# A change to a kernel

A Trainium2 kernel in raw Bass. Each change is traced through the code before it is run; then its result is given, and at the end why.

## The inputs

From the reference program:

~~~python
kernel_name = 'mk_decoder_preln_d1_seqx_r4_e0f460'
~~~

The reference program's inputs, by name, type and shape:

~~~text
x: float32 [16, 256, 512]
ctx_2048: float32 [16, 256, 512]
L0_attn_q_w: float32 [512, 512]
L0_attn_q_b: float32 [512]
L0_attn_k_w: float32 [512, 512]
L0_attn_k_b: float32 [512]
L0_attn_v_w: float32 [512, 512]
L0_attn_v_b: float32 [512]
L0_attn_o_w: float32 [512, 512]
L0_attn_o_b: float32 [512]
L0_xattn_ssm_kernel: float32 [32, 512]
L0_xattn_D: float32 [32]
L0_ffn_w_gate_up: float32 [2816, 512]
L0_ffn_w_down: float32 [512, 1408]
~~~

## The kernel

This version passes the check below. Parts that the changes do not touch are left out, as marked.

~~~python
from contextlib import ExitStack
import concourse.bass as bass
from concourse import mybir
F32 = mybir.dt.float32
F32R = mybir.dt.float32r
F16 = mybir.dt.float16
BF16 = mybir.dt.bfloat16
ALU = mybir.AluOpType
ACT = mybir.ActivationFunctionType
AX_X = mybir.AxisListType.X
P = 128
B, S, D = 16, 256, 512
TT, DT = S // P, D // P
H, HD = 16, 32
# ... lines 15 to 21 left out
LT = D // P
# ... lines 23 to 27 left out
TAPS = D + P
I_FF = 1408
CH = [(0, 512), (512, 512), (1024, 384)]
IT = I_FF // P
QMAX, EPS_Q = 127.0, 1e-8
FAR = 3.0e38
UP = 64.0
MAGIC = 1.5 * 2.0 ** 23
def reached(eng, sem, value):
    if not isinstance(value, int) or value > 0:
        eng.wait_ge(sem, value)
def shifted(tile, n, d0, nd):
# ... lines 40 to 43 left out
    return bass.AP(ap.tensor, ap.offset + d0 * HB, dims)
def alone(eng, sem):
    eng.wait_ge(sem, 1)
# ... lines 47 to 50 left out
JOBS0 = ([("X", m, 0, 0, 0) for m in range(TT)] + [("QK", m, 0, 0, 0) for m in range(DT)]
         + [("V", m, 0, 0, 0) for m in range(TT)] + [("X", m, 1, 0, 0) for m in range(TT)]
         + [("V", m, 1, 0, 0) for m in range(TT)])
# ... lines 54 to 56 left out
def round_jobs(i):
    return [j for j in ROUND if not isinstance(i, int) or 0 <= i + j[2] < B and (i, j[0]) != (0, "V")]
def count_before(i, size):
    if isinstance(i, int):
# ... lines 61 to 66 left out
def first_bank(i):
    return jobs_before(i if isinstance(i, int) else LOOP0) % G
def x_before(i):
    n_o = 2 if not isinstance(i, int) or i > 1 else 0
    return jobs_before(i) - n_o
def decoder(nc, x, ctxr, kerpad, dvec, wqT, wkT, wvT, woT, bq, bk, bv, bo, w1, w2, eye, anti, mask, out):
    x1d = nc.dram_tensor("x_after_attention", (B, S, D), F32, kind="Internal").ap()
    kvd = nc.dram_tensor("kv_pairs", (NQ, P, 2 * PM * PAIRS * HB), F16, kind="Internal").ap()
    tapd = nc.dram_tensor("taps", (NH, 2, TAPS), F16, kind="Internal").ap()
    with ExitStack() as top:
        eye_f = top.enter_context(nc.sbuf_tensor("eye_f", [P, P], F32))
        eye_b = top.enter_context(nc.sbuf_tensor("eye_b", [P, P], BF16))
        w_raw = [top.enter_context(nc.sbuf_tensor(f"w_raw{p}", [P, DT, D], F32)) for p in range(2)]
        with ExitStack() as ctx:
            attention(nc, ctx, x, wqT, wkT, wvT, woT, bq, bk, bv, bo, w1, eye, mask, x1d, eye_f, eye_b, w_raw,
                      ctxr, kerpad, dvec, kvd, tapd)
        with ExitStack() as ctx:
            mixer(nc, ctx, x1d, kvd, tapd, w1, w2, out, eye_f, eye_b, w_raw)
def attention(nc, ctx, x, wqT, wkT, wvT, woT, bq, bk, bv, bo, w1, eye, mask, x1d, eye_f, eye_b, w_raw,
              ctxr, kerpad, dvec, kvd, tapd):
    sb = lambda n, s, d: ctx.enter_context(nc.sbuf_tensor(n, s, d))
    ps = lambda n, s, d: ctx.enter_context(nc.psum_tensor(n, s, d))
    sem = lambda n: ctx.enter_context(nc.semaphore(n))
    w_hi = [sb(f"w{n}_hi", [P, DT, D], F16) for n in "qkvo"]
    w_lo = [sb(f"w{n}_lo", [P, DT, D], F16) for n in "qkvo"]
    mask_f = sb("mask_f", [P, S], F32)
    masked = [sb(f"masked{p}", [P, PCOL], F32) for p in range(2)]
    bq_s, bk_s = sb("bq_s", [P, DT], F32), sb("bk_s", [P, DT], F32)
    bv_b, bo_b = sb("bv_b", [P, D], F32), sb("bo_b", [P, D], F32)
    half_neg = sb("half_neg", [P, TT], F32)
# ... lines 97 to 104 stand in the diff
    mv = sb("mv", [P, TT, 2], F32)
    var_e = sb("var_e", [P, TT], F32)
    rstd = sb("rstd", [P, TT], F32)
    xT_hi = [sb(f"xT_hi{p}", [P, DT, S], F16) for p in range(2)]
    xT_lo = [sb(f"xT_lo{p}", [P, DT, S], F16) for p in range(2)]
    q_hi, q_lo = sb("q_hi", [P, DT, S], F16), sb("q_lo", [P, DT, S], F16)
    k_hi, k_lo = sb("k_hi", [P, DT, S], F16), sb("k_lo", [P, DT, S], F16)
    q_st = [sb(f"q_st{p}", [3 * HD, HPT, DT, S], F16) for p in range(2)]
    k_st = [sb(f"k_st{p}", [3 * HD, HPT, DT, S], F16) for p in range(2)]
    v_hi = [sb(f"v_hi{p}", [P, TT, H, VP], F16) for p in range(2)]
    v_lo = [sb(f"v_lo{p}", [P, TT, H, VP], F16) for p in range(2)]
    negmax = sb("negmax", [P, 2, TT], F32)
# ... lines 117 to 119 left out
    rsum = sb("rsum", [P, 2, TT, HPT], F32)
    att = [sb(f"att{p}", [P, TT, D], F32) for p in range(2)]
    aT_hi = sb("aT_hi", [P, TT, DT, P], F16)
    aT_lo = sb("aT_lo", [P, TT, DT, P], F16)
# ... lines 124 to 142 left out
    x_loaded = sem("x_loaded")
# ... lines 144 to 147 left out
    rstd_done = sem("rstd_done")
    raw_stats = sem("raw_stats")
    xn_done = sem("xn_done")
# ... lines 151 to 171 left out
        sem(n) for n in ("taps_in", "taps_made", "taps_high", "taps_low", "taps_stored"))
    has = lambda jobs, name: any(j[0] == name for j in jobs)
    his = lambda jobs, k: sum(j[0] != "O" for j in jobs[:k])
    SMALLS = [(bq_raw[:], bq), (bk_s[:], bk), (mask_f[:, S - P:], mask), (bv_b[:], bv.broadcast_to([P, D])), (bo_b[:], bo.broadcast_to([P, D]))]
    SMALL = len(SMALLS)
    def stack_parts(p):
        for j in range(HPT):
            rows = slice(HD * j, HD * j + HD)
            for r, (q, k) in enumerate(((q_hi, k_hi), (q_hi, k_lo), (q_lo, k_hi))):
                yield q_st[p][HD * r:HD * r + HD, j], q[rows]
                yield k_st[p][HD * r:HD * r + HD, j], k[rows]
    with nc.Block() as block:
        @block.sync
        def _(sp):
# ... lines 186 to 192 stand in the diff
            def stack(i, p, before):
                alone(sp, started)
                sp.wait_ge(g_free, before)
                for dst, src in stack_parts(p):
                    sp.dma_start(dst, src).then_inc(stacked, 16)
            def residual(i):
                sp.dma_start(x_res[:], x[bass.ds(i, 1)].rearrange("a (t p) d -> p (a t) d", p=P)).then_inc(res_loaded, 16)
            def store(i, done):
                alone(sp, started)
                sp.wait_ge(g_free, done)
                sp.dma_start(x1d[bass.ds(i, 1)].rearrange("a (t p) d -> p (a t) d", p=P), x_out[:]).then_inc(x_stored, 16)
            def load_ctx(i, k):
                alone(sp, started)
                reached(sp, kv_made, i * 4 + k - 1)
                sp.dma_start(c_in[k % 2][:], ctxr[bass.ds(i * 2 + k // 2, 1), :, PM * (k % 2):PM * (k % 2) + PM, :]
                             .rearrange("h p m c -> p (h m) c")).then_inc(ctx_in[k % 2], 16)
            def store_pairs(i, k):
                alone(sp, started)
                sp.wait_ge(kv_low, i * 4 + k + 1)
                sp.dma_start(kvd[bass.ds(i * 4 + k, 1)].rearrange("q p c -> p (q c)"),
# ... lines 213 to 220 left out
            sp.dma_start(tap_f[:, 0:D], kerpad[:, 0, :]).then_inc(taps_in, 16)
            sp.dma_start(tap_f[:, D:D + P - 1], kerpad[:, P - 1, D - P + 1:D]).then_inc(taps_in, 16)
# ... lines 223 to 226 left out
            def body(i, p):
                jobs = round_jobs(i)
                first, last = isinstance(i, int) and i == 0, isinstance(i, int) and i == B - 1
# ... lines 230 to 253 left out
            for g in range(2):
                sp.dma_start(w_raw[g][:], w1[g * DT * P:(g + 1) * DT * P].rearrange("(t p) d -> p t d", p=P)).then_inc(ahead_in, 16)
# ... lines 256 to 269 left out
        def _(pool):
# ... lines 271 to 274 left out
            def norm(i):
                pool.wait_ge(stats_done, i + 1)
                nc.gpsimd.tensor_tensor(var_e[:], mv[:, :, 1], eps[:], ALU.add).then_inc(var_done, 1)
                pool.wait_ge(var_done, i + 1)
                nc.gpsimd.tensor_tensor(rstd[:], var_e[:], half_neg[:], ALU.pow).then_inc(rstd_done, 1)
            def value_bias(i, p, g):
                pool.wait_ge(att_done, i * HPT + g + 1)
                a = att[p][:, :, g * P:(g + 1) * P]
                nc.gpsimd.tensor_tensor(a, a, bv_b[:, None, g * P:(g + 1) * P].broadcast_to([P, TT, P]),
                                        ALU.add).then_inc(attb_done, 1)
            def pairs(i, k):
# ... lines 286 to 288 left out
                nc.gpsimd.tensor_tensor(f[:, :, 0:4 * w].rearrange("p m (d c) -> p m d c", d=4),
                                        c[:, :, None, 0:w].broadcast_to([P, PM, 4, w]), shifted(c, PM, 0, 4), ALU.mult)
                nc.gpsimd.tensor_tensor(f[:, :, 4 * w:], c[:, :, 0:w // 2], c[:, :, w // 2:w], ALU.mult).then_inc(kv_made, 1)
# ... lines 292 to 301 left out
            def body(i, p):
                jobs = round_jobs(i)
                first = isinstance(i, int) and i == 0
                if has(jobs, "O"):
                    value_bias(i - 1, 1 - p, HPT - 1)
                    pool.wait_ge(res_loaded, i * 16)
                    nc.gpsimd.tensor_tensor(x_res[:], x_res[:], bo_b[:, None, :].broadcast_to([P, TT, D]),
# ... lines 309 to 333 left out
            nc.gpsimd.tensor_tensor(x_res[:], x_res[:], bo_b[:, None, :].broadcast_to([P, TT, D]),
                                    ALU.add).then_inc(res_biased, 1)
        @block.tensor
        def _(pe):
# ... lines 338 to 347 left out
            def job(i, p, n, k, jobs, step, bank, x_done):
# ... lines 349 to 351 left out
                if name == "X":
                    pe.wait_ge(xn_done, (i + off) * TT + m + 1)
                    for t in range(DT):
                        mm = nc.tensor.transpose(bank[:, t * P:(t + 1) * P], x_n[:, m, t * P:(t + 1) * P], eye_f[:])
# ... lines 356 to 386 left out
            def scores(hn, h, p):
                reached(pe, max_done, hn - 1)
# ... lines 389 to 393 left out
            def turn(hn, h):
                pe.wait_ge(exp_done, hn + 1)
                reached(pe, plo_done, hn - 1)
# ... lines 397 to 399 left out
            def values(hn, h, gn, p):
                pe.wait_ge(plo_done, hn + 1)
# ... lines 402 to 414 left out
            for k, j in enumerate(JOBS0):
# ... lines 416 to 419 left out
                job(0, 0, k, k, JOBS0, 0, g_ps[k % G], TT)
            pe.wait_ge(w_split, 4)
            pe.wait_ge(small_done, 1)
            def body(i, p):
                jobs, n0, bank0 = round_jobs(i), jobs_before(i), first_bank(i)
                first = isinstance(i, int) and i == 0
                pe.wait_ge(stacked, (i + 1) * (24 * 16))
                for s in range(H):
                    hn = i * H + s
                    scores(hn, s, p)
                    if s >= 2 or not first:
                        turn(hn - 2, (s - 2) % H)
# ... lines 432 to 438 left out
                    if s >= 3 or not first:
                        values(hn - 3, (s - 3) % H, i * HPT + (s - 3) // HPT, p if s >= 3 else 1 - p)
# ... lines 441 to 447 left out
            for s in (H, H + 1, H + 2):
                hn = (B - 1) * H + s
                if s < H + 2:
                    turn(hn - 2, s - 2)
                values(hn - 3, s - 3, (B - 1) * HPT + (s - 3) // HPT, 1)
# ... lines 453 to 456 left out
        def _(act):
            def high(i, p, n, job, bank):
# ... lines 459 to 463 left out
                if name == "X":
                    ins = nc.scalar.copy(xT_hi[q][:, :, m * P:(m + 1) * P], bank[:].rearrange("p (t c) -> p t c", t=DT))
                if name == "A":
                    ins = nc.scalar.copy(aT_hi[:, m], bank[:].rearrange("p (t c) -> p t c", t=DT))
                if name == "QK":
                    if m == 0:
                        reached(act, stacked, (i + off) * (24 * 16))
                    nc.scalar.activation(q_hi[:, m, :], bank[:, 0:S], ACT.Identity, bias=bq_s[:, m:m + 1])
                    ins = nc.scalar.activation(k_hi[:, m, :], bank[:, S:2 * S], ACT.Identity, bias=bk_s[:, m:m + 1])
                if name == "V":
                    ins = nc.scalar.copy(v_hi[q][:, m, :, 0:HD], bank[:].rearrange("p (h c) -> p h c", h=H))
                ins.then_inc(g_hi, 1)
            def exps(hn, h):
                act.wait_ge(max_done, hn + 1)
                reached(act, t_full, hn - 1)
                for t, (at, w) in enumerate(((0, P), (P, S))):
                    ins = nc.scalar.activation(prob[h % 2][:, at:at + w], masked[h % 2][:, at:at + w], ACT.Exp,
                                               bias=negmax[:, h % 2, t:t + 1], scale=-1.0)
                ins.then_inc(exp_done, 1)
            def prob_high(hn, h):
                act.wait_ge(t_full, hn + 1)
                reached(act, pv_done, hn - 1)
# ... lines 486 to 490 left out
            def weights_high(n):
# ... lines 492 to 494 left out
                else:
                    nc.scalar.activation(w_hi[n][:], raw[n], ACT.Copy, scale=UP).then_inc(w_hi_done, 1)
# ... lines 497 to 505 left out
            for k, j in enumerate(JOBS0):
                if k == TT:
# ... lines 508 to 512 left out
            def body(i, p):
                jobs, n0, bank0 = round_jobs(i), jobs_before(i), first_bank(i)
                for s in range(H + 1):
                    hn = i * H + s
# ... lines 517 to 519 left out
                    if s < H:
                        if s >= 2 or not (isinstance(i, int) and i == 0):
                            prob_high(hn - 2, (s - 2) % H)
                        exps(hn, s)
                    if s == PAIRS_HIGH[3] and not (isinstance(i, int) and i == 0):
# ... lines 525 to 535 left out
            for s in (H, H + 1):
                prob_high((B - 1) * H + s - 2, s - 2)
# ... lines 538 to 542 left out
        def _(dve):
            def low(i, p, n, job, bank, h):
                name, m, off, _, _ = job
                q = (p + off) % 2
                if name == "O":
# ... lines 548 to 550 left out
                    nc.vector.scalar_tensor_tensor(out=x_out[:, m, :], in0=bank[:], scalar=1.0 / UP, in1=x_res[:, m, :],
                                                   op0=ALU.mult, op1=ALU.add).then_inc(g_free, 1)
                    return
                dve.wait_ge(g_hi, h + 1)
                if name == "X":
                    ins = nc.vector.tensor_tensor(xT_lo[q][:, :, m * P:(m + 1) * P], bank[:].rearrange("p (t c) -> p t c", t=DT),
                                                  xT_hi[q][:, :, m * P:(m + 1) * P], ALU.subtract)
                if name == "A":
                    ins = nc.vector.tensor_tensor(aT_lo[:, m], bank[:].rearrange("p (t c) -> p t c", t=DT),
                                                  aT_hi[:, m], ALU.subtract)
                if name == "QK":
                    nc.vector.scalar_tensor_tensor(out=q_lo[:, m, :], in0=bank[:, 0:S], scalar=bq_s[:, m:m + 1],
                                                   in1=q_hi[:, m, :], op0=ALU.add, op1=ALU.subtract)
                    ins = nc.vector.scalar_tensor_tensor(out=k_lo[:, m, :], in0=bank[:, S:2 * S], scalar=bk_s[:, m:m + 1],
                                                         in1=k_hi[:, m, :], op0=ALU.add, op1=ALU.subtract)
                if name == "V":
                    ins = nc.vector.tensor_tensor(v_lo[q][:, m, :, 0:HD], bank[:].rearrange("p (h c) -> p h c", h=H),
                                                  v_hi[q][:, m, :, 0:HD], ALU.subtract)
                ins.then_inc(g_free, 1)
# ... lines 570 to 576 stand in the diff
                for t in range(TT):
                    ins = nc.vector.bn_aggr(mv[:, t, :], stats[:, t, :])
                ins.then_inc(stats_done, 1)
            def normalise(i, after):
                dve.wait_ge(rstd_done, i + 1)
                reached(dve, g_full, after)
                for t in range(TT):
                    nc.vector.tensor_scalar(x_n[:, t, :], x_in[:, t, :], mv[:, t, 0:1], rstd[:, t:t + 1],
                                            ALU.subtract, ALU.mult).then_inc(xn_done, 1)
            def maxima(hn, h):
                for count in (hn + 1, hn - 1):
                    if not isinstance(count, int):
                        dve.lower_val(count)
                alone(dve, small_done)
                dve.wait_ge(s_full, hn + 1)
                reached(dve, exp_done, hn - 1)
                for t, (at, w) in enumerate(((0, P), (P, S))):
                    ins = nc.vector.tensor_tensor_reduce(masked[h % 2][:, at:at + w], s_ps[h % 2][:, at:at + w], mask_f[:, S - w:S],
                                                         -1.0, FAR, ALU.add, ALU.min, negmax[:, h % 2, t:t + 1])
                ins.then_inc(max_done, 1)
            def prob_low(hn, h):
                dve.wait_ge(phi_done, hn + 1)
                nc.vector.tensor_tensor(pT_lo[h % 2][:], t_ps[h % 2][:, 0:PCOL], pT_hi[h % 2][:],
                                        ALU.subtract).then_inc(plo_done, 1)
            def divide(gn, g, p):
                dve.wait_ge(pv_done, (gn + 1) * HPT)
                o = o_ps[:, 0:TT * HPT * VW].rearrange("p (t h c) -> p t h c", t=TT, h=HPT)
# ... lines 604 to 606 left out
                for t in range(TT):
                    ins = nc.vector.tensor_tensor(
                        att[p][:, t, g * P:(g + 1) * P].rearrange("p (h c) -> p h c", h=HPT), o[:, t, :, 0:HD],
                        rsum[:, g % 2, t, :].unsqueeze(2).broadcast_to([P, HPT, HD]), ALU.mult)
                ins.then_inc(att_done, 1)
            def weights_low(n):
                dve.wait_ge(w_hi_done, n + 1)
                if n < 2:
                    nc.vector.tensor_tensor(w_lo[n][:], raw[n], w_hi[n][:], ALU.subtract).then_inc(w_split, 1)
                else:
# ... lines 617 to 622 stand in the diff
            dve.wait_ge(w_in[0], 16)
            nc.vector.tensor_scalar(raw[0], raw[0], SCALE, None, ALU.mult).then_inc(wq_scaled, 1)
            normalise(0, 0)
            weights_low(0)
            weights_low(1)
            dve.wait_ge(small_done, 1)
            for k, j in enumerate(JOBS0):
                if k == TT:
                    row_stats(1)
                    normalise(1, TT)
                    weights_low(2)
                low(0, 0, k, j, g_ps[k % G], k)
            weights_low(3)
            def body(i, p):
                jobs, n0, h0, bank0 = round_jobs(i), jobs_before(i), hi_before(i), first_bank(i)
# ... lines 638 to 648 stand in the diff
                    if s < H and (s >= 2 or not first):
                        prob_low(hn - 2, (s - 2) % H)
                    if s == 8 and has(jobs, "X"):
                        row_stats(i + 2)
                    if s == 10 and has(jobs, "X"):
                        normalise(i + 2, x_before(i))
            for i in range(LOOP0):
                body(i, i % 2)
# ... lines 657 to 661 left out
            for s in (H, H + 1):
                prob_low((B - 1) * H + s - 2, s - 2)
# ... lines 664 to 666 left out
                low(B, 0, n0 + k, j, g_ps[(n0 + k) % G], h0 + his(JOBS_END, k))
def mixer(nc, ctx, x1d, kvd, tapd, w1, w2, out, eye_f, eye_b, w_raw):
    sb = lambda n, s, d: ctx.enter_context(nc.sbuf_tensor(n, s, d))
    ps = lambda n, s, d: ctx.enter_context(nc.psum_tensor(n, s, d))
    sem = lambda n: ctx.enter_context(nc.semaphore(n))
    OT1, OT2 = w1.shape[0] // P, w2.shape[0] // P
    w1T = sb("w1T", [P, DT, 2 * I_FF], BF16)
    w2T = sb("w2T", [P, IT, D], BF16)
# ... lines 675 to 682 stand in the diff
    x_r = sb("x_r", [P, D], F32)
    kv = [sb(f"kv{p}", [P, 2, 2, PM, PAIRS * HB], F16) for p in range(2)]
    toep = [sb(f"toep{p}", [P, 2, D], F16) for p in range(2)]
    started = sem("started")
# ... lines 687 to 704 stand in the diff
        alone(sp, started)
        reached(sp, xq_done, h - 1)
        for half in range(2):
            sp.dma_start(x_ln[p][half * 64:half * 64 + 64, :], tokens(x1d, h, half)).then_inc(ln_loaded[p], 16)
    def load_conv(sp, h, p):
        alone(sp, started)
        reached(sp, y_full, (h - 1) * LT)
        taps = tapd[bass.ds(h, 1)]
        windows = bass.AP(taps.tensor, taps.offset, [[1, P], [TAPS, 2], [1, D]])
        sp.dma_start(toep[p][:], windows).then_inc(toep_loaded[p], 16)
        alone(sp, started)
        sp.dma_start(kv[p][:].rearrange("p g a m c -> p g (a m c)"),
                     kvd[bass.ds(h * 2, 2)].rearrange("g p c -> p g c")).then_inc(kv_loaded[p], 16)
    def load_res(sp, h):
        alone(sp, started)
        reached(sp, x2_done, h)
        for half in range(2):
            sp.dma_start(x_r[half * 64:half * 64 + 64, :], tokens(x1d, h, half)).then_inc(res_in, 16)
    def first_loads(sp):
        sp.sem_inc(started, 1)
        load_prep(sp, 0, 0)
# ... lines 726 to 735 stand in the diff
    tree4 = sb("tree4", [P, 2, 4 * HJ * HB], F32)
    tree2 = sb("tree2", [P, 2, 2 * HJ * HB], F32)
# ... lines 738 to 744 stand in the diff
    amax, vmax, v_rec, x_mul = (sb(n, [P, 1], F32) for n in ("amax", "vmax", "v_rec", "x_mul"))
    sx = [sb(f"sx{p}", [P, 1], F32) for p in range(2)]
    xiT = sb("xiT", [P, DT, P], BF16)
    gate = sb("gate", [P, I_FF], F32)
    silu = sb("silu", [P, I_FF], F32)
    up = sb("up", [P, I_FF], F32)
    hid = sb("hid", [P, I_FF], F32)
    hid_t = sb("hid_t", [P, I_FF], F32)
# ... lines 753 to 760 stand in the diff
    y_out = sb("y_out", [P, D], F32)
    y_ps = [ps(f"y_ps{p}", [P, 2, 512], F32) for p in range(2)]
    f_ps = [ps(f"f_ps{p}", [P, 512], F32) for p in range(2)]
    a_ps = ps("a_ps", [P, 512], F32)
    b_ps = ps("b_ps", [P, 1024], BF16)
    TURN = [(f_ps[1][:].bitcast(BF16), 8, IT - 8), (b_ps[:], 0, 8)]
    def rounds(eng, body):
# ... lines 768 to 774 left out
    live = lambda h, loop: loop or (isinstance(h, int) and 0 <= h < NH)
    with nc.Block() as block:
        @block.sync
        def _(sp):
            def body(r, p, loop=False):
# ... lines 780 to 783 left out
                if live(r, loop) and not (isinstance(r, int) and r == 0):
                    load_res(sp, r)
                if live(r - 3, loop):
                    alone(sp, started)
# ... lines 788 to 793 left out
        def _(pe):
            def conv(h, p, lt, halves=(0, 1)):
# ... lines 796 to 800 left out
                for half in halves:
                    dst = y_ps[lt % 2][:, half, 0:PAIRS * HB]
                    for mt in range(lt + 1):
                        taps, c = slice((lt - mt) * P, (lt - mt + 1) * P), kv[p][:, mt // 2]
# ... lines 805 to 817 left out
            def mixed(h, p):
                pe.wait_ge(yT_done, (h + 1) * LT)
                reached(pe, down_done, h - 2)
                pe.wait_ge(qt_done, h + 2 if not (isinstance(h, int) and h == NH - 1) else NH)
# ... lines 822 to 824 left out
            def hidden_turned(h, part):
# ... lines 826 to 828 left out
                else:
                    pe.wait_ge(xiT_done, min(h + 2, NH) if isinstance(h, int) else h + 2)
# ... lines 831 to 834 left out
            def tokens_turned(h):
                pe.wait_ge(xi_done, h + 1)
# ... lines 837 to 840 left out
            def gate_up(h, c, sides=(0, 1)):
                at, w = CH[c]
                if c == 0 and sides[0] == 0:
                    pe.wait_ge(xiT_done, h + 1)
                for side, free in ((side, (gate_done, up_done)[side]) for side in sides):
# ... lines 846 to 848 left out
                    for t in range(DT):
                        mm = nc.tensor.matmul(f_ps[side][:, 0:w], xiT[:, t, :], w1T[:, t, side * I_FF + at:side * I_FF + at + w],
                                              start=t == 0, stop=t == DT - 1)
                    mm.then_inc(f_full, 1)
            def project_down(h, part):
                pe.wait_ge(hiT_done, h * 2 + part + 1)
                t0, n = TURN[part][1:]
                if part == 0:
                    pe.wait_ge(x2_done, min(h + 3, NH) if isinstance(h, int) else h + 3)
                    reached(pe, down_done, h)
                for t in range(t0, t0 + n):
                    mm = nc.tensor.matmul(a_ps[:], hiT[:, t, :], w2T[:, t, :], start=t == TURN[0][1], stop=t == 7)
# ... lines 861 to 863 left out
            def body(r, p, loop=False):
                conv_live, ffn_live, down_live = live(r, loop), live(r - 2, loop), live(r - 3, loop)
                if conv_live:
                    conv(r, p, 0)
                if ffn_live:
# ... lines 869 to 876 left out
                if ffn_live:
# ... lines 878 to 881 left out
                if ffn_live:
# ... lines 883 to 885 left out
                if ffn_live:
# ... lines 887 to 895 left out
                if conv_live:
                    conv(r, p, 3, (1,))
            rounds(pe, body)
        @block.scalar
        def _(act):
            def normalise(h, p):
                act.wait_ge(shift2_done, h + 1)
# ... lines 903 to 910 stand in the diff
                act.wait_ge(xt_done, h + 1)
                reached(act, xi_full, h)
                nc.scalar.activation(x_i[:], x_t[:], ACT.Copy, bias=-MAGIC).then_inc(xi_done, 1)
            def round_hidden(h):
                def scaled(c):
                    at, w = CH[c]
                    if c == 0:
                        act.wait_ge(shi_done, h + 1)
                    nc.scalar.activation(hid_t[:, at:at + w], hid[:, at:at + w], ACT.Copy, bias=MAGIC,
                                         scale=sh_inv[:, 0:1]).then_inc(ht_done, 1)
                def whole(c):
                    at, w = CH[c]
                    act.wait_ge(ht_done, h * 3 + c + 1)
                    reached(act, hi_full, h * 2 - 1 if c == 2 else h * 2)
                    nc.scalar.activation(hid_i[:, at:at + w], hid_t[:, at:at + w], ACT.Copy, bias=-MAGIC).then_inc(hi_done, 1)
# ... lines 926 to 936 left out
            def queries_out(h, p):
# ... lines 938 to 940 left out
                for a in range(2):
                    nc.scalar.copy(qT[p][:, :, a, 0:64], q[:, :, a])
                    ins = nc.scalar.copy(qT[p][:, :, a, 64:96], q[:, :, a, 0:32])
                ins.then_inc(qt_done, 1)
            def tokens_out(h):
                act.wait_ge(xi_full, h + 1)
                reached(act, f_full, h * 6)
                nc.scalar.copy(xiT[:], b_ps[:, 0:D].rearrange("p (t c) -> p t c", t=DT)).then_inc(xiT_done, 1)
            def silus(h, p, c):
                at, w = CH[c]
                act.wait_ge(gate_done, h * 3 + c + 1)
                reached(act, hid_done, h * 3 + c - 2)
                nc.scalar.activation(silu[:, at:at + w], gate[:, at:at + w], ACT.Silu, scale=sx[p][:, 0:1]).then_inc(silu_done, 1)
            normalise(0, 0)
            queries_out(0, 0)
            def hold(h, p):
                reached(act, out_done, h)
                act.wait_ge(x2_done, h + 1)
                nc.scalar.copy(x2_held[:], x2[p][:]).then_inc(hold_done, 1)
            def body(r, p, loop=False):
                ffn_live = live(r - 2, loop)
# ... lines 962 to 964 left out
                if ffn_live:
# ... lines 966 to 968 left out
                if ffn_live:
# ... lines 970 to 972 left out
                if ffn_live:
# ... lines 974 to 980 left out
                if ffn_live:
# ... lines 982 to 985 left out
        def _(pool):
            def inv_std(done, h, mv, var, var_done, rstd, rstd_done):
                pool.wait_ge(done, h + 1)
                nc.gpsimd.tensor_tensor(var[:], mv[:, 1:2], eps2[:], ALU.add).then_inc(var_done, 1)
                pool.wait_ge(var_done, h + 1)
                nc.gpsimd.tensor_tensor(rstd[:], var[:], half_neg2[:], ALU.pow).then_inc(rstd_done, 1)
# ... lines 992 to 1004 left out
                pool.wait_ge(down_done, h + 1)
                pool.wait_ge(hold_done, h + 1)
                reached(pool, out_stored, h * 32)
                nc.gpsimd.tensor_tensor(y_out[:], down[:], x2_held[:], ALU.add).then_inc(out_done, 1)
            def hiddens(h, c):
                at, w = CH[c]
                pool.wait_ge(silu_done, h * 3 + c + 1)
# ... lines 1012 to 1026 stand in the diff
                if live(r + 1, loop):
                    first_norm(r + 1)
                if conv_live:
                    tree(r, p, 0)
# ... lines 1031 to 1037 stand in the diff
                if conv_live:
                    tree(r, p, 1)
                if ffn_live:
                    hiddens(r - 2, 2)
                if live(r - 3, loop):
                    outs(r - 3)
                if conv_live:
                    tree(r, p, 2)
# ... lines 1046 to 1048 left out
        def _(dve):
            def stats(x, st, st_done):
                nc.vector.bn_stats(st[:], x[:]).then_inc(st_done, 1)
            def aggregate(h, st, st_done, mv, mv_done):
                count = h + 1
                if not isinstance(h, int):
                    dve.lower_val(count)
                alone(dve, st_done)
                dve.wait_ge(st_done, count)
                nc.vector.bn_aggr(mv[:], st[:]).then_inc(mv_done, 1)
            def ln_stats(h, p):
                dve.wait_ge(ln_loaded[p], 16 * (h + 2 - p))
                stats(x_ln[p], st2, st2_done)
            def products(h, p, lt):
# ... lines 1063 to 1070 left out
                nc.vector.tensor_tensor(o[:, :, 0:4 * w].rearrange("p a (d c) -> p a d c", d=4), y4,
                                        shifted(q, 2, 0, 4), ALU.mult)
# ... lines 1073 to 1075 left out
                nc.vector.tensor_tensor(bass.AP(ap.tensor, ap.offset + 33 * HB, dims), y4[:, :, 1:4, :],
                                        q[:, :, None, 0:w].broadcast_to([P, 2, 3, w]), ALU.mult)
                y5 = y[:, :, 4 * w:4 * w + w // 2]
                nc.vector.tensor_tensor(o_slots[:, :, 32:60:9, :], y5.rearrange("p a (i b) -> p a i b", b=HB),
                                        q[:, :, w // 2:w].rearrange("p a (i b) -> p a i b", b=HB), ALU.mult)
                nc.vector.tensor_tensor(o[:, :, 60 * HB:], y5, q[:, :, 0:w // 2], ALU.mult).then_inc(prod_done, 1)
            def hidden_max(h, c):
                at, w = CH[c]
# ... lines 1084 to 1097 stand in the diff
            def second_residual(h, p):
                dve.wait_ge(yt_full, h + 1)
                dve.wait_ge(res_in, 32 * (h + 1))
                reached(dve, hold_done, h - 1)
                nc.vector.tensor_tensor(x2[p][:], a_ps[:], x_r[:], ALU.add).then_inc(x2_done, 1)
            def token_max(h):
                dve.wait_ge(xc_done, h + 1)
                nc.vector.tensor_reduce(amax[:], x_c[:], AX_X, ALU.max, apply_absolute_value=True).then_inc(amax_done, 1)
# ... lines 1106 to 1119 stand in the diff
                nc.vector.scalar_tensor_tensor(out=down[:], in0=a_ps[:], scalar=sh[:, 0:1], in1=s2_b[:],
                                               op0=ALU.mult, op1=ALU.mult).then_inc(down_done, 1)
            def gates_scaled(h, c):
                at, w = CH[c]
                dve.wait_ge(f_full, h * 6 + 2 * c + 1)
                reached(dve, silu_done, h * 3 + c - 2)
                nc.vector.tensor_tensor(gate[:, at:at + w], f_ps[0][:, 0:w], s1_b[:, at:at + w], ALU.mult).then_inc(gate_done, 1)
            def ups_scaled(h, c):
                at, w = CH[c]
                dve.wait_ge(f_full, h * 6 + 2 * c + 2)
                reached(dve, hid_done, h * 3 + c - 2)
                nc.vector.tensor_tensor(up[:, at:at + w], f_ps[1][:, 0:w], s1_b[:, I_FF + at:I_FF + at + w],
                                        ALU.mult).then_inc(up_done, 1)
            ln_stats(0, 0)
            aggregate(0, st2, st2_done, mv2, mv2_done)
            def body(r, p, loop=False):
                conv_live, ffn_live = live(r, loop), live(r - 2, loop)
# ... lines 1137 to 1140 left out
                if ffn_live:
                    gates_scaled(r - 2, 0)
                if live(r + 1, loop):
                    aggregate(r + 1, st2, st2_done, mv2, mv2_done)
# ... lines 1145 to 1148 left out
                if ffn_live:
                    ups_scaled(r - 2, 0)
                if live(r - 1, loop):
                    dve.wait_ge(x2_done, r)
                    stats(x2[1 - p], st3, st3_done)
                if ffn_live:
                    gates_scaled(r - 2, 1)
                if live(r - 1, loop):
                    aggregate(r - 1, st3, st3_done, mv3, mv3_done)
                if ffn_live:
                    ups_scaled(r - 2, 1)
                    hidden_max(r - 2, 0)
                if live(r - 1, loop):
                    token_max(r - 1)
                if live(r - 3, loop):
                    down_scaled(r - 3)
# ... lines 1165 to 1189 stand in the diff
        ps = lambda n, s, d: ctx.enter_context(nc.psum_tensor(n, s, d))
        sem = lambda n: ctx.enter_context(nc.semaphore(n))
        n_all, n_ahead = OT1 + OT2, 2 * DT
        units = [(n, 2) for n in range(0, OT1, 2)] + [(n, 1) for n in range(OT1, n_all)]
        is1 = lambda u: units[u][0] < OT1
        pieces = [(u, b, nb) for u in range(len(units)) for b, nb in (((0, 8),) if is1(u) else ((0, 8), (8, IT - 8)))]
        first_piece = [min(k for k, q in enumerate(pieces) if q[0] == u) for u in range(len(units))] + [len(pieces)]
        loads = [(n_ahead, 2), (n_ahead + 2, 4), (n_ahead + 6, OT1 - n_ahead - 6), (OT1, 2), (OT1 + 2, OT2 - 2)]
        raw1 = sb("raw1", [P, OT1 - n_ahead, D], F32)
# ... lines 1199 to 1203 left out
        wmax, scale, inv = (sb(n, [P, n_all], F32) for n in ("wmax", "scale", "inv"))
# ... lines 1205 to 1212 left out
        width = lambda u: 2 * D if is1(u) else I_FF
# ... lines 1214 to 1219 left out
        def w1_halves(u, q):
            n = units[u][0]
            return (turn_ps[q % 4][:].rearrange("p (k t c) -> p k t c", k=2, t=DT),
                    w1T[:, :, n * P:(n + 2) * P].rearrange("p t (k c) -> p k t c", k=2))
        with nc.Block() as block:
            @block.sync
            def _(sp):
                for g, (n, k) in enumerate(loads):
                    src, n0 = (w1, n) if n < OT1 else (w2, n - OT1)
                    sp.dma_start(raw(n, k), src[n0 * P:(n0 + k) * P].rearrange("(t p) d -> p t d", p=P)).then_inc(loaded[g], 16)
                first_loads(sp)
            @block.gpsimd
# ... lines 1232 to 1239 stand in the diff
                    reached(pool, spread, u - 1)
                    for c in range(k):
                        ins = nc.gpsimd.tensor_scalar(diag[u % 2][:, c * P:(c + 1) * P], eye_f[:], scale[:, n + c:n + c + 1], None, ALU.mult)
                    ins.then_inc(diag_done, 1)
            @block.vector
            def _(dve):
                def take(u):
                    n = units[u][0]
                    for q in range(first_piece[u], first_piece[u + 1]):
                        _, b, nb = pieces[q]
                        dve.wait_ge(turned, q + 1)
                        if is1(u):
                            src, dst = w1_halves(u, q)
                            ins = nc.vector.tensor_copy(dst[:, 0], src[:, 0])
                        else:
                            src = turn_ps[q % 4][:, 0:nb * P].rearrange("p (t c) -> p t c", t=nb)
                            ins = nc.vector.tensor_copy(w2T[:, b:b + nb, (n - OT1) * P:(n - OT1 + 1) * P], src)
                        ins.then_inc(taken, 1)
# ... lines 1258 to 1262 left out
                for u, (n, k) in enumerate(units):
                    cols = slice(n, n + k)
# ... lines 1265 to 1267 left out
                    nc.vector.tensor_reduce(wmax[:, cols], raw(n, k), AX_X, ALU.max, apply_absolute_value=True).then_inc(max_done, 1)
# ... lines 1269 to 1273 left out
                    nc.vector.tensor_scalar(scale[:, cols], wmax[:, cols], 1.0 / QMAX, EPS_Q, ALU.mult, ALU.max).then_inc(scale_done, 1)
                    dve.wait_ge(scale_done, u + 1)
                    nc.vector.reciprocal(inv[:, cols], scale[:, cols]).then_inc(inv_done, 1)
# ... lines 1277 to 1280 left out
            def _(act):
                def spread_copy(u):
                    n, k = units[u]
                    act.wait_ge(spread, u + 1)
                    dst = s1_b[:, n * P:(n + k) * P] if is1(u) else s2_b[:, (n - OT1) * P:(n - OT1 + 1) * P]
                    nc.scalar.activation(dst, sc_ps[u % 2][:, 0:k * P], ACT.Copy, scale=1.0 if is1(u) else 1.0 / QMAX).then_inc(spread_out, 1)
                for u, (n, k) in enumerate(units):
# ... lines 1288 to 1290 left out
                    for c in range(k):
                        ins = nc.scalar.activation(rows[u % 2][:, c * w:(c + 1) * w], raw(n + c).rearrange("p a d -> p (a d)"), ACT.Copy,
                                                   bias=MAGIC, scale=inv[:, n + c:n + c + 1])
                    ins.then_inc(row_done, 1)
# ... lines 1295 to 1318 left out
def kernel(**inputs):
# ... lines 1320 to 1329 left out
    toep = np.stack([pad[:, p + 1:p + 1 + D] for p in range(P)], axis=1)
    cols = lambda v: np.ascontiguousarray(v.reshape(DT, P).T)
    arrays = {
# ... lines 1333 to 1335 left out
        "bv": a["L0_attn_v_b"].reshape(1, D), "bo": a["L0_attn_o_b"].reshape(1, D),
        "w1": a["L0_ffn_w_gate_up"], "w2": a["L0_ffn_w_down"],
# ... lines 1338 to 1343 left out
    out = nc.dram_tensor("out_0", (B, S, D), F32, kind="ExternalOutput").ap()
# ... lines 1345 to 1347 left out
~~~

## The check

Each version is built for the chip and then run in the instruction-level simulator with its race detector on. The run must end, and the outputs must be finite and agree with the reference within bounds. A version can fail by a data race, a semaphore race, a deadlock, NaN or inf, wrong values, a read of memory that it has not written, or a refusal by the build. The simulator fills memory that was never written with NaN and refuses most reads of bytes that still belong to an earlier tile.

## Change 1, to the kernel above

~~~diff
--- before.py
+++ after.py
@@ -97,8 +97,8 @@
     eps = sb("eps", [P, TT], F32)
     raw = [w_raw[n % 2][:] for n in range(4)]
     bq_raw = sb("bq_raw", [P, DT], F32)
-    x_in = sb("x_in", [P, TT, D], F32)
-    x_n = sb("x_n", [P, TT, D], F32)
+    x_in = sb("x_in", [P, TT, D + 1], F32)
+    x_n = sb("x_n", [P, TT, D + 1], F32)
     x_res = sb("x_res", [P, TT, D], F32)
     x_out = sb("x_out", [P, TT, D], F32)
     stats = sb("stats", [P, TT, 6], F32)
@@ -186,7 +186,7 @@
             def load(i):
                 alone(sp, started)
                 reached(sp, xn_done, i * TT)
-                sp.dma_start(x_in[:], x[bass.ds(i, 1)].rearrange("a (t p) d -> p (a t) d", p=P)).then_inc(x_loaded, 16)
+                sp.dma_start(x_in[:, :, 0:D], x[bass.ds(i, 1)].rearrange("a (t p) d -> p (a t) d", p=P)).then_inc(x_loaded, 16)
             def load_weights(n, w):
                 reached(sp, w_split, n - 1)
                 sp.dma_start(raw[n], w.rearrange("(t p) o -> p t o", p=P)).then_inc(w_in[n], 16)
@@ -570,7 +570,7 @@
             def row_stats(i):
                 dve.wait_ge(x_loaded, 16 * (i + 1))
                 for t in range(TT):
-                    ins = nc.vector.bn_stats(stats[:, t, :], x_in[:, t, :])
+                    ins = nc.vector.bn_stats(stats[:, t, :], x_in[:, t, 0:D])
                 ins.then_inc(raw_stats, 1)
                 alone(dve, raw_stats)
                 dve.wait_ge(raw_stats, i + 1)
@@ -617,6 +617,7 @@
                     nc.vector.scalar_tensor_tensor(out=w_lo[n][:], in0=raw[n], scalar=UP, in1=w_hi[n][:],
                                                    op0=ALU.mult, op1=ALU.subtract).then_inc(w_split, 1)
             nc.vector.memset(half_neg[:], -0.5)
+            nc.vector.memset(x_in[:, :, D:], 0.0)
             nc.vector.memset(mask_f[:, 0:S - P], 0.0)
             nc.vector.memset(eps[:], EPS_LN)
             row_stats(0)
@@ -638,11 +639,11 @@
                 first = isinstance(i, int) and i == 0
                 for s in range(H + 1):
                     hn = i * H + s
-                    if s < H:
-                        maxima(hn, s)
                     if s % HPT == 3 and (s > 3 or not first):
                         g = (s // HPT - 1) % HPT
                         divide(i * HPT + s // HPT - 1, g, p if s > 3 else 1 - p)
+                    if s < H:
+                        maxima(hn, s)
                     for k, j in enumerate(jobs):
                         if j[4] == s - 1:
                             low(i, p, n0 + k, j, g_ps[(bank0 + k) % G], h0 + his(jobs, k))
@@ -675,8 +676,6 @@
     s1_b = sb("s1_b", [P, 2 * I_FF], F32)
     s2_b = sb("s2_b", [P, D], F32)
     half_neg2 = sb("half_neg2", [P, 1], F32)
-    minus_one = sb("minus_one", [P, 1], F32)
-    least = sb("least", [P, 1], F32)
     eps2 = sb("eps2", [P, 1], F32)
     tokens = lambda t, h, half: t[half * HB:(half + 1) * HB, bass.ds(h * HJ, HJ), :].rearrange("b i d -> i b d")
     x_ln = [sb(f"x_ln{p}", [P, D], F32) for p in range(2)]
@@ -687,18 +686,18 @@
     ln_loaded, kv_loaded, toep_loaded = ([sem(f"{n}{p}") for p in range(2)] for n in ("ln_loaded", "kv_loaded", "toep_loaded"))
     res_in = sem("res_in")
     st2_done, mv2_done, var2_done, rstd2_done, xq_done = (sem(n) for n in ("st2_done", "mv2_done", "var2_done", "rstd2_done", "xq_done"))
-    neg2_done, shift2_done = sem("neg2_done"), sem("shift2_done")
+    shift2_done = sem("shift2_done")
     qt_full, qt_done = sem("qt_full"), sem("qt_done")
     y_full, prod_done = sem("y_full"), sem("prod_done")
     t4_done, t2_done, yT_done = sem("t4_done"), sem("t2_done"), sem("yT_done")
     yt_full, x2_done, hold_done = sem("yt_full"), sem("x2_done"), sem("hold_done")
     st3_done, mv3_done, var3_done, rstd3_done = (sem(n) for n in ("st3_done", "mv3_done", "var3_done", "rstd3_done"))
-    nm_done, xc_done, amax_done, vmax_done, vrec_done, sx_done, xmul_done, xt_done, xi_done = (
-        sem(n) for n in ("nm_done", "xc_done", "amax_done", "vmax_done", "vrec_done", "sx_done", "xmul_done", "xt_done", "xi_done"))
+    xc_done, amax_done, vmax_done, vrec_done, sx_done, xmul_done, xt_done, xi_done = (
+        sem(n) for n in ("xc_done", "amax_done", "vmax_done", "vrec_done", "sx_done", "xmul_done", "xt_done", "xi_done"))
     xi_full, xiT_done = sem("xi_full"), sem("xiT_done")
     f_full, gate_done, silu_done, up_done, hid_done = (sem(n) for n in ("f_full", "gate_done", "silu_done", "up_done", "hid_done"))
-    hmax3_done, sh_done, shr_done, shi_done = (
-        sem(n) for n in ("hmax3_done", "sh_done", "shr_done", "shi_done"))
+    hmax3_done, hmax_done, sh_done, shr_done, shi_done = (
+        sem(n) for n in ("hmax3_done", "hmax_done", "sh_done", "shr_done", "shi_done"))
     ht_done, hi_done, hi_full, hiT_done = sem("ht_done"), sem("hi_done"), sem("hi_full"), sem("hiT_done")
     d_full, down_done, out_done, out_stored = sem("d_full"), sem("down_done"), sem("out_done"), sem("out_stored")
     def load_prep(sp, h, p):
@@ -726,10 +725,10 @@
         load_conv(sp, 0, 0)
         load_prep(sp, 1, 1)
         load_res(sp, 0)
-    ffn_weights(nc, w1, w2, w1T, w2T, s1_b, s2_b, half_neg2, minus_one, least, eps2,
+    ffn_weights(nc, w1, w2, w1T, w2T, s1_b, s2_b, half_neg2, eps2,
                 eye_f, eye_b, w_raw, OT1, OT2, first_loads)
     st2, mv2, var2, rstd2 = sb("st2", [P, 6], F32), sb("mv2", [P, 2], F32), sb("var2", [P, 1], F32), sb("rstd2", [P, 1], F32)
-    neg2, shift2 = sb("neg2", [P, 1], F32), sb("shift2", [P, 1], F32)
+    shift2 = sb("shift2", [P, 1], F32)
     x_q = sb("x_q", [P, D], F32)
     qT = [sb(f"qT{p}", [P, LT, 2, WRAP * HB], F32) for p in range(2)]
     prod = [sb(f"prod{p}", [P, 2, HJ * HJ * HB], F32) for p in range(2)]
@@ -738,7 +737,6 @@
     yT = [sb(f"yT{p}", [P, LT, P], F32) for p in range(2)]
     x2 = [sb(f"x2_{p}", [P, D], F32) for p in range(2)]
     st3, mv3, var3, rstd3 = sb("st3", [P, 6], F32), sb("mv3", [P, 2], F32), sb("var3", [P, 1], F32), sb("rstd3", [P, 1], F32)
-    neg_mean = sb("neg_mean", [P, 1], F32)
     x_c = sb("x_c", [P, D], F32)
     x_t = sb("x_t", [P, D], F32)
     x_i = sb("x_i", [P, D], BF16)
@@ -753,8 +751,7 @@
     hid_i = sb("hid_i", [P, I_FF], BF16)
     hiT = sb("hiT", [P, IT, P], BF16)
     hmax3 = sb("hmax3", [P, len(CH)], F32)
-    sh3 = [sb(f"sh{c}", [P, 1], F32) for c in range(len(CH))]
-    sh = sh3[-1]
+    hmax, sh = sb("hmax", [P, 1], F32), sb("sh", [P, 1], F32)
     sh_rec, sh_inv = sb("sh_rec", [P, 1], F32), sb("sh_inv", [P, 1], F32)
     x2_held = sb("x2_held", [P, D], F32)
     down = sb("down", [P, D], F32)
@@ -903,8 +900,8 @@
                 reached(act, qt_full, h)
                 nc.scalar.activation(x_q[:], x_ln[p][:], ACT.Identity, bias=shift2[:, 0:1], scale=rstd2[:, 0:1]).then_inc(xq_done, 1)
             def center(h, p):
-                act.wait_ge(nm_done, h + 1)
-                nc.scalar.activation(x_c[:], x2[p][:], ACT.Identity, bias=neg_mean[:, 0:1]).then_inc(xc_done, 1)
+                act.wait_ge(mv3_done, h + 1)
+                nc.scalar.activation(x_c[:], x2[p][:], ACT.Identity, bias=mv3[:, 0:1], scale=-1.0).then_inc(xc_done, 1)
             def round_tokens(h):
                 act.wait_ge(xmul_done, h + 1)
                 nc.scalar.activation(x_t[:], x_c[:], ACT.Copy, bias=MAGIC, scale=x_mul[:, 0:1]).then_inc(xt_done, 1)
@@ -1012,15 +1009,14 @@
                 pool.wait_ge(up_done, h * 3 + c + 1)
                 reached(pool, ht_done, h * 3 + c - 2)
                 nc.gpsimd.tensor_tensor(hid[:, at:at + w], silu[:, at:at + w], up[:, at:at + w], ALU.mult).then_inc(hid_done, 1)
-            def negate_mean(h):
-                pool.wait_ge(mv3_done, h + 1)
-                nc.gpsimd.tensor_tensor(neg_mean[:], mv3[:, 0:1], minus_one[:], ALU.mult).then_inc(nm_done, 1)
             def first_norm(h):
                 inv_std(mv2_done, h, mv2, var2, var2_done, rstd2, rstd2_done)
-                nc.gpsimd.tensor_tensor(neg2[:], mv2[:, 0:1], minus_one[:], ALU.mult).then_inc(neg2_done, 1)
-                pool.wait_ge(rstd2_done, h + 1)
-                pool.wait_ge(neg2_done, h + 1)
-                nc.gpsimd.tensor_tensor(shift2[:], neg2[:], rstd2[:], ALU.mult).then_inc(shift2_done, 1)
+                count = h + 1
+                if not isinstance(h, int):
+                    pool.lower_val(count)
+                alone(pool, rstd2_done)
+                pool.wait_ge(rstd2_done, count)
+                nc.gpsimd.tensor_scalar(shift2[:], mv2[:, 0:1], rstd2[:, 0:1], -1.0, ALU.mult, ALU.mult).then_inc(shift2_done, 1)
             first_norm(0)
             def body(r, p, loop=False):
                 conv_live, ffn_live = live(r, loop), live(r - 2, loop)
@@ -1031,7 +1027,6 @@
                 if ffn_live:
                     hiddens(r - 2, 0)
                 if live(r - 1, loop):
-                    negate_mean(r - 1)
                     inv_std(mv3_done, r - 1, mv3, var3, var3_done, rstd3, rstd3_done)
                 if ffn_live:
                     hiddens(r - 2, 1)
@@ -1084,14 +1079,12 @@
                 dve.wait_ge(hid_done, h * 3 + c + 1)
                 nc.vector.tensor_reduce(hmax3[:, c:c + 1], hid[:, at:at + w], AX_X, ALU.max,
                                         apply_absolute_value=True).then_inc(hmax3_done, 1)
-            def hidden_most(h, p, c):
-                dve.wait_ge(hmax3_done, 3 * h + c + 1)
-                reached(dve, sh_done, 3 * h + c)
-                so_far = least if c == 0 else sh3[c - 1]
-                nc.vector.scalar_tensor_tensor(out=sh3[c][:], in0=hmax3[:, c:c + 1], scalar=sx[p][:, 0:1], in1=so_far[:],
-                                               op0=ALU.mult, op1=ALU.max).then_inc(sh_done, 1)
             def hidden_scale(h, p):
-                dve.wait_ge(sh_done, 3 * (h + 1))
+                dve.wait_ge(hmax3_done, 3 * (h + 1))
+                nc.vector.tensor_reduce(hmax[:], hmax3[:], AX_X, ALU.max).then_inc(hmax_done, 1)
+                dve.wait_ge(hmax_done, h + 1)
+                nc.vector.tensor_scalar(sh[:], hmax[:], sx[p][:, 0:1], QMAX * EPS_Q, ALU.mult, ALU.max).then_inc(sh_done, 1)
+                dve.wait_ge(sh_done, h + 1)
                 nc.vector.reciprocal(sh_rec[:], sh[:]).then_inc(shr_done, 1)
                 dve.wait_ge(shr_done, h + 1)
                 nc.vector.tensor_scalar(sh_inv[:], sx[p][:], sh_rec[:, 0:1], QMAX, ALU.mult, ALU.mult).then_inc(shi_done, 1)
@@ -1106,14 +1099,13 @@
             def token_most(h):
                 dve.wait_ge(amax_done, h + 1)
                 dve.wait_ge(rstd3_done, h + 1)
-                nc.vector.scalar_tensor_tensor(out=vmax[:], in0=amax[:], scalar=rstd3[:, 0:1], in1=least[:],
-                                               op0=ALU.mult, op1=ALU.max).then_inc(vmax_done, 1)
+                nc.vector.tensor_scalar(vmax[:], amax[:], rstd3[:, 0:1], QMAX * EPS_Q, ALU.mult, ALU.max).then_inc(vmax_done, 1)
             def token_scale(h, p):
                 dve.wait_ge(vmax_done, h + 1)
                 nc.vector.reciprocal(v_rec[:], vmax[:]).then_inc(vrec_done, 1)
                 nc.vector.tensor_scalar(sx[p][:], vmax[:], 1.0 / QMAX, None, ALU.mult).then_inc(sx_done, 1)
                 dve.wait_ge(vrec_done, h + 1)
-                nc.vector.tensor_scalar(x_mul[:], rstd3[:], v_rec[:, 0:1], QMAX, ALU.mult, ALU.mult).then_inc(xmul_done, 1)
+                nc.vector.tensor_scalar(x_mul[:], rstd3[:], v_rec[:, 0:1], -QMAX, ALU.mult, ALU.mult).then_inc(xmul_done, 1)
             def down_scaled(h):
                 dve.wait_ge(d_full, h + 1)
                 reached(dve, out_done, h)
@@ -1165,25 +1157,21 @@
                 if live(r - 1, loop):
                     token_most(r - 1)
                 if ffn_live:
-                    hidden_most(r - 2, p, 0)
                     gates_scaled(r - 2, 2)
                     ups_scaled(r - 2, 2)
                 if live(r - 1, loop):
                     token_scale(r - 1, 1 - p)
                 if ffn_live:
                     hidden_max(r - 2, 1)
-                if ffn_live:
-                    hidden_most(r - 2, p, 1)
                 if conv_live:
                     products(r, p, 2)
                 if ffn_live:
                     hidden_max(r - 2, 2)
-                    hidden_most(r - 2, p, 2)
                     hidden_scale(r - 2, p)
                 if conv_live:
                     products(r, p, 3)
             rounds(dve, body)
-def ffn_weights(nc, w1, w2, w1T, w2T, s1_b, s2_b, half_neg2, minus_one, least, eps2,
+def ffn_weights(nc, w1, w2, w1T, w2T, s1_b, s2_b, half_neg2, eps2,
                 eye_f, eye_b, w_raw, OT1, OT2, first_loads):
     with ExitStack() as ctx:
         sb = lambda n, s, d: ctx.enter_context(nc.sbuf_tensor(n, s, d))
@@ -1232,8 +1220,6 @@
             def _(pool):
                 nc.gpsimd.memset(ones[:], 1.0).then_inc(ones_set, 1)
                 nc.gpsimd.memset(half_neg2[:], -0.5)
-                nc.gpsimd.memset(minus_one[:], -1.0)
-                nc.gpsimd.memset(least[:], QMAX * EPS_Q)
                 nc.gpsimd.memset(eps2[:], EPS_LN)
                 for u, (n, k) in enumerate(units):
                     pool.wait_ge(scale_done, u + 1)
~~~

### Trace

1. Hunks in order.
   - `x_in` and `x_n` become `[P, TT, D + 1]`.
   - `load` writes `x_in[:, :, 0:D]`, and `bn_stats` reads `x_in[:, t, 0:D]`.
   - A new DVE memset fills `x_in[:, :, D:]`.
   - In the attention DVE body, `divide` moves ahead of `maxima`.
   - `minus_one`, `least`, `neg2`, `neg_mean`, `sh3` go, with semaphores `neg2_done` and `nm_done`. `hmax`, `sh` and `hmax_done` arrive.
   - `center` uses `mv3` as bias with scale -1.0, and waits `mv3_done`.
   - `negate_mean` goes. `first_norm` makes `shift2` with one Pool `tensor_scalar`.
   - `hidden_most` goes. `hidden_scale` reduces `hmax3`, then scales and clamps.
   - `token_most` uses an immediate floor, and `x_mul` uses `-QMAX`.
   - `ffn_weights` loses two arguments and two memsets.

2. Is column 512 of `x_in` ever read unwritten? `normalise` still reads `x_in[:, t, :]`, now 513 elements. The DMA writes elements 0 to 511 of each row; the only writer of 512 is `memset(x_in[:, :, D:], 0.0)`, queued on DVE before `row_stats(0)`. `normalise(0, 0)` waits `rstd_done >= 1`, which follows Pool's `stats_done`, which follows `bn_aggr`, behind `raw_stats`, incremented by a `bn_stats` queued after the memset on the strict FIFO DVE queue. Written first. Later loads never touch the column, so trip 1 and trip 15 read the same zero.

3. Does that memset race with load 0? Rows are 2052 bytes; the DMA covers bytes 0–2047 and 2052–4099, the memset 2048–2051 and 4100–4103. The bytes are disjoint.

4. Is the wide output harmful? `x_n[:, t, :]` has 513 elements on both sides, and the extra one holds (0 - mean)*rstd, finite. The transpose reads `x_n[:, m, t * P:(t + 1) * P]`, at most column 511. `bn_stats` still sees 512 elements. Growth is 16 bytes a partition. Nothing reaches a result.

5. Can `divide` before `maxima` deadlock? At s=7, i=0, `divide` takes gn=0 and waits `pv_done >= 4`, so the values of heads 0..3. PE issues `values(3)` in step 6. `maxima(7)` waits `s_full >= 8`, from `scores(7)` in PE step 7, issued after step 6 on PE. So the wait of `maxima(7)` already lay behind the matmuls that `divide` needs. In step 6, `scores(6)` needs `max_done >= 5`, `turn(4)` needs `exp_done >= 5`, and `values(3)` needs `plo_done >= 4`; the DVE supplies the first and the last from `maxima(4)` and from `prob_low(3)` at s=5, and ACT supplies `exp_done` from `exps(4)`, which waits for `maxima(4)`. None needs `maxima(7)`.

6. Other trips: s=3 of round i>0 takes the previous round's group 3, whose head 15 is valued at PE step 2. s=15 takes group 2, whose head 11 is valued at step 14. Each precedes the scores that `maxima` at that s awaits. The job bodies of PE are left out in part, but PE already had to pass step s-1 before the `maxima(s)` of the earlier order could run. `divide` writes `att` and `rsum`; `maxima` touches `masked`, `negmax`, `s_ps`. No shared bytes, so the swap only shifts timing.

7. Sign of the centred tokens. `x_c` is now mean - x2. `token_max` takes the absolute value, and `x_mul` carries -127, so `x_t = x_c*x_mul + MAGIC` keeps the old value. The printed readers of `x_c` are these two. ScalarE computes func(scale*in + bias), with bias allowed as a `[128,1]` operand, as the Trainium skill states in its page on activation LUTs; `exps` already pairs such a bias with scale=-1.0.

8. Is `mv3` overwritten while ACT reads it? Bias `mv3[:, 0:1]` is read by `center(h)`, which increments `xc_done`. DVE's `token_max(h)` waits `xc_done >= h+1` in body h+1, after `aggregate(h)`; `aggregate(h+1)` comes in body h+2. The read is over. For `x_c` itself, `center(h+1)` waits `mv3_done >= h+2`, from a DVE instruction after `token_max(h)`; that wait holds the rewrite back.

9. Waits lost with `negate_mean`: `nm_done` told ACT, and through `xc_done` DVE, that Pool had passed `first_norm(r + 1)`. Does `mv2` still stay intact for the `shift2` read? `token_most(r - 1)` waits `rstd3_done >= r`, incremented by Pool's `inv_std` on `mv3`, queued after `first_norm(r + 1)` in body r. `aggregate(r + 2)` of the next body therefore follows the `shift2` read of `mv2`, even without `nm_done`.

10. `first_norm`: `tensor_scalar(shift2, mv2[:, 0:1], rstd2[:, 0:1], -1.0, mult, mult)` gives -mean*rstd. Pool waits `rstd2_done` at count h+1 before it, so `rstd2` is complete; h=0 waits 1, h=1 waits 2. `diag` already uses a Pool `tensor_scalar` with a pointer scalar. Overwriting `shift2` raises the same question as overwriting `rstd2`: one ACT instruction reads both, and the `rstd2` write comes earlier on Pool. Whatever order protects `rstd2` protects `shift2` too. The left-out lines before `aggregate` are not needed for this.

11. `hidden_scale`: `hmax3_done` gains 3 per h, and the wait is 3*(h+1): 3, 6 and so on. The reduce `[P,3]` to `[P,1]` increments `hmax_done`; the wait is h+1. Then sh = max(hmax*sx, QMAX*EPS_Q), `sh_done` h+1, then the reciprocal. Each DVE producer is waited on before its reader, as the Trainium skill demands for VectorE read-after-write. With sx positive, the maximum of products equals the product of the maximum, so the value stays.

12. Is `sh` still needed when rewritten? `down_scaled(h)` runs in body h+3 ahead of `hidden_scale(h + 1)` there, on the same DVE queue, and the rewrite waits `hmax_done`, incremented by a reduce queued after that read. `sh_done` now counts one per h; its printed waits match. `sx[p]` of token h is written in body h+1 and read in body h+2 after `f_full` waits, which depend on `xmul_done` through ACT and PE, so the write is settled.

13. `hmax3` column 0 for h+1 is rewritten after the reduce, whose `hmax_done` was awaited. `token_most` waits `amax_done` and `rstd3_done` before reading both, and one pointer plus one immediate matches the form of `x_mul`. The printed uses of `least`, `minus_one`, `neg2` and `neg_mean` are all gone, and the `ffn_weights` call and definition agree.

14. Weighing: no fault followed from the printed lines. The riskiest new access is `normalise` reading column 512 of `x_in`, closed by `nc.vector.memset(x_in[:, :, D:], 0.0)` ahead of the `raw_stats` chain. Next is the direct `mv3` read by ACT, closed by the `xc_done` wait in `token_max`. The remaining doubt is in left-out lines that might use `x_in` whole or count `sh_done`. The version should pass.

Verdict before the run: it passes the check (chance of passing: 88 in 100).

### Result

The version passed the check. It also gave the right result on a Trainium2 chip.

## Why change 1 passed

A near version failed with a data race:

~~~text
RaceCondition: Single-core race (core 0)
WRITE(x_n) without proper synchronization with prior op WRITE(x_n) which is DVE instruction #10, but this WRITE is only synchronized with DVE instructions through #8.
Prior Instruction I-4987 : DVE TensorScalarPtr wait:S[rstd_done]>=1 out=[dt.float32@x_n_set:[[1025, 128], [1, 513]]] in=[dt.float32@x_in_set:[[1025, 128], [1, 513]], dt.float32@mv_set:[[4, 128], [1, 1]], dt.float32@rstd_set:[[2, 128], [1, 1]]] op0=AluOpType.subtract reverse0=False op1=AluOpType.mult reverse1=False apply_transpose=False is_tensor_scalar_addr=False is_scalar_tensor_tensor=False is_tensor_tensor_scan=False negate_second_output=False  update:S[xn_done]++1
[cut]
~~~

From that version to this one (the hunks that bear on the fault; 4 others are left out):

~~~diff
--- before.py
+++ after.py
@@ -98,8 +98,6 @@
     raw = [w_raw[n % 2][:] for n in range(4)]
     bq_raw = sb("bq_raw", [P, DT], F32)
-    x_in_odd = sb("x_in", [P, TT * D + 1], F32)
-    x_n_odd = sb("x_n", [P, TT * D + 1], F32)
-    x_in = x_in_odd[:, 0:TT * D].rearrange("p (t d) -> p t d", t=TT)
-    x_n = x_n_odd[:, 0:TT * D].rearrange("p (t d) -> p t d", t=TT)
+    x_in = sb("x_in", [P, TT, D + 1], F32)
+    x_n = sb("x_n", [P, TT, D + 1], F32)
     x_res = sb("x_res", [P, TT, D], F32)
     x_out = sb("x_out", [P, TT, D], F32)
@@ -584,6 +582,5 @@
                 reached(dve, g_full, after)
                 for t in range(TT):
-                    odd = slice(t * D, t * D + D + 1)
-                    nc.vector.tensor_scalar(x_n_odd[:, odd], x_in_odd[:, odd], mv[:, t, 0:1], rstd[:, t:t + 1],
+                    nc.vector.tensor_scalar(x_n[:, t, :], x_in[:, t, :], mv[:, t, 0:1], rstd[:, t:t + 1],
                                             ALU.subtract, ALU.mult).then_inc(xn_done, 1)
             def maxima(hn, h):
~~~

The easiest place to break is `normalise`: two `tensor_scalar` instructions follow each other on DVE with no wait between them, and each now covers 513 elements. What keeps them apart is `x_n = sb("x_n", [P, TT, D + 1], F32)`. Each t has its own padded row, so t=0 writes elements 0 to 512 and t=1 writes 513 to 1025.

The near version had 1025 elements a partition and took `odd = slice(t * D, t * D + D + 1)`. There t=0 covers 0 to 512 and t=1 covers 512 to 1024, so both write element 512. The message prints the earlier write, I-4987, as `[[1025, 128], [1, 513]]` on `x_n`. It says the later write is synchronized with DVE only through #8, while I-4987 is #10. The later write is cut off; it is likely the t=1 instruction.

The rule comes from the message: two overlapping writes on VectorE need a wait or an explicit drain between them, queue order alone not counting. The Trainium skill shows the same missing order for a VectorE read after write. The `tensor_scalar` pair without a wait also stands in the kernel before the change; there, rows of D elements kept the writes disjoint.

The trace in hindsight. The forecast was right, but the deciding point is only half reached. Step 3 gives the 2052-byte row pitch of `x_in` and uses it for the load. No step asks whether the two unwaited `x_n` writes overlap; step 14 ranks the filling of column 512 as the main risk instead.

Step 9 concludes more than its argument shows: "`aggregate(r + 2)` of the next body therefore follows the `shift2` read". In body 0, `live(r - 1, loop)` is false, so `token_most` does not run. That argument covers r of 1 and more, not `aggregate(1)` or `aggregate(2)`, whose order the printed lines do not show.

In step 6, the claim that `divide` writes `rsum` rests on left-out lines. The pass settles step 14's doubt about left-out uses of `x_in` and `sh_done`.

To carry over. When rows that back-to-back VectorE instructions write are widened by a pad element, check that the row pitch grew too; if one row's pad is the next row's first element, the two writes overlap with no wait between them.
